# Retiming the first sequence's start-up schedule: next-sequence load, token sums and mixing steps

A Trainium2 kernel in Tile, reviewed for correctness before it was run.

## The reference

~~~python
import numpy as np
import jax
import jax.numpy as jnp
def _softmax(x, axis=-1):
    return jax.nn.softmax(x, axis=axis)
def _gelu(x):
    return jax.nn.gelu(x, approximate=True)
def _silu(x):
    return jax.nn.silu(x)
def _sigmoid(x):
    return jax.nn.sigmoid(x)
def _layernorm(x, axis=-1, eps=1e-05):
    m = jnp.mean(x, axis=axis, keepdims=True)
    v = jnp.var(x, axis=axis, keepdims=True)
    return (x - m) / jnp.sqrt(v + eps)
def _scatter_add(tgt, idx, src, axis=0):
    return tgt.at[idx].add(src)
def _segment_sum(src, seg, n):
    return jax.ops.segment_sum(src, seg, n)
kernel_name = 'mk_prb_d1_jaxref_r4_004917'
def setup_inputs(seed: int=0):
    np.random.seed(seed)
    _w = jnp.asarray
    def _L0_attn_setup():
        import jax, jax.numpy as jnp
        from jax import lax
        import numpy as np
        DIM = 256
        HID = 384
        K = 4
        C_CONST = 8.0
        def _hawk_forward(x, Wg, Wi, conv_w, conv_b, lru_Wi, lru_bi, lru_Wg, lru_bg, lam, Wo):
            H = Wg.shape[0]
            k = conv_w.shape[-1]
            gate = jnp.einsum('bsd,hd->bsh', x, Wg)
            u = jnp.einsum('bsd,hd->bsh', x, Wi)
            y = lax.conv_general_dilated(u.transpose(0, 2, 1), conv_w, window_strides=(1,), padding=[(k - 1, 0)], dimension_numbers=('NCH', 'OIH', 'NCH'), feature_group_count=H) + conv_b[None, :, None]
            y = y.transpose(0, 2, 1)
            ig = jax.nn.sigmoid(jnp.einsum('bsh,gh->bsg', y, lru_Wi) + lru_bi)
            rg = jax.nn.sigmoid(jnp.einsum('bsh,gh->bsg', y, lru_Wg) + lru_bg)
            alpha = jnp.exp(-C_CONST * jax.nn.softplus(lam) * rg)
            beta = jnp.sqrt(1.0 - alpha ** 2 + 1e-06)
            xbeta = beta * ig * y
            def combine(c1, c2):
                a1, b1 = c1
                a2, b2 = c2
                return (a1 * a2, a2 * b1 + b2)
            _, h = lax.associative_scan(combine, (alpha, xbeta), axis=1)
            return jnp.einsum('bsh,dh->bsd', jax.nn.gelu(gate, approximate=False) * h, Wo)
        key = jax.random.key(seed)
        ks = jax.random.split(key, 12)
        d, h = (DIM, HID)
        x = jax.random.normal(ks[0], (4, 1024, d), dtype=jnp.float32)
        Wg = jax.random.normal(ks[1], (h, d), dtype=jnp.float32) * d ** (-0.5)
        Wi = jax.random.normal(ks[2], (h, d), dtype=jnp.float32) * d ** (-0.5)
        conv_w = jax.random.normal(ks[3], (h, 1, K), dtype=jnp.float32) * (1.0 / K) ** 0.5
        conv_b = jax.random.normal(ks[4], (h,), dtype=jnp.float32) * 0.02
        lru_Wi = jax.random.normal(ks[5], (h, h), dtype=jnp.float32) * h ** (-0.5)
        lru_bi = jnp.zeros((h,), dtype=jnp.float32)
        lru_Wg = jax.random.normal(ks[6], (h, h), dtype=jnp.float32) * h ** (-0.5)
        lru_bg = jnp.zeros((h,), dtype=jnp.float32)
        lam = jnp.linspace(-4.323, -9.0, h, dtype=jnp.float32)
        Wo = jax.random.normal(ks[7], (d, h), dtype=jnp.float32) * h ** (-0.5)
        return {'x': x, 'Wg': Wg, 'Wi': Wi, 'conv_w': conv_w, 'conv_b': conv_b, 'lru_Wi': lru_Wi, 'lru_bi': lru_bi, 'lru_Wg': lru_Wg, 'lru_bg': lru_bg, 'lam': lam, 'Wo': Wo}
    _L0_attn_in = _L0_attn_setup()
    def _L0_ffn_setup():
        import jax, jax.numpy as jnp
        import numpy as np
        DIM = 256
        def _reference_tuple_inner(x, W_r, W_k, W_v, mu_r, mu_k):
            B, T, C = x.shape
            x_prev = jnp.concatenate([jnp.zeros((B, 1, C), x.dtype), x[:, :-1, :]], axis=1)
            xr = mu_r * x + (1.0 - mu_r) * x_prev
            xk = mu_k * x + (1.0 - mu_k) * x_prev
            r = jax.nn.sigmoid(jnp.einsum('btc,dc->btd', xr, W_r))
            k = jnp.einsum('btc,dc->btd', xk, W_k)
            k_act = jnp.square(jax.nn.relu(k))
            out = r * jnp.einsum('btc,dc->btd', k_act, W_v)
            new_state = x[:, -1, :]
            return (out, new_state)
        key = jax.random.key(seed)
        ks = jax.random.split(key, 6)
        B, T, C = (8, 512, DIM)
        x = jax.random.normal(ks[0], (B, T, C), dtype=jnp.float32)
        s = 1.0 / np.sqrt(C)
        W_r = jax.random.uniform(ks[1], (C, C), jnp.float32, -s, s)
        W_k = jax.random.uniform(ks[2], (C, C), jnp.float32, -s, s)
        W_v = jax.random.uniform(ks[3], (C, C), jnp.float32, -s, s)
        mu_r = jax.random.uniform(ks[4], (C,), jnp.float32)
        mu_k = jax.random.uniform(ks[5], (C,), jnp.float32)
        return {'x': x, 'W_r': W_r, 'W_k': W_k, 'W_v': W_v, 'mu_r': mu_r, 'mu_k': mu_k}
    _L0_ffn_in = _L0_ffn_setup()
    _d = {'L0_attn_x': _L0_attn_in['x'], 'L0_attn_Wg': _L0_attn_in['Wg'], 'L0_attn_Wi': _L0_attn_in['Wi'], 'L0_attn_conv_w': _L0_attn_in['conv_w'], 'L0_attn_conv_b': _L0_attn_in['conv_b'], 'L0_attn_lru_Wi': _L0_attn_in['lru_Wi'], 'L0_attn_lru_bi': _L0_attn_in['lru_bi'], 'L0_attn_lru_Wg': _L0_attn_in['lru_Wg'], 'L0_attn_lru_bg': _L0_attn_in['lru_bg'], 'L0_attn_lam': _L0_attn_in['lam'], 'L0_attn_Wo': _L0_attn_in['Wo'], 'L0_ffn_W_r': _L0_ffn_in['W_r'], 'L0_ffn_W_k': _L0_ffn_in['W_k'], 'L0_ffn_W_v': _L0_ffn_in['W_v'], 'L0_ffn_mu_r': _L0_ffn_in['mu_r'], 'L0_ffn_mu_k': _L0_ffn_in['mu_k']}
    _x0 = _d['L0_attn_x']
    _d['L0_attn_x'] = jax.random.normal(jax.random.fold_in(jax.random.key(seed), 1), (8, 1024, 256), dtype=_x0.dtype)
    del _x0
    return _d
def reference(L0_attn_x, L0_attn_Wg, L0_attn_Wi, L0_attn_conv_w, L0_attn_conv_b, L0_attn_lru_Wi, L0_attn_lru_bi, L0_attn_lru_Wg, L0_attn_lru_bg, L0_attn_lam, L0_attn_Wo, L0_ffn_W_r, L0_ffn_W_k, L0_ffn_W_v, L0_ffn_mu_r, L0_ffn_mu_k):
    def _L0_attn_ref(x, Wg, Wi, conv_w, conv_b, lru_Wi, lru_bi, lru_Wg, lru_bg, lam, Wo):
        import jax, jax.numpy as jnp
        from jax import lax
        import numpy as np
        DIM = 256
        HID = 384
        K = 4
        C_CONST = 8.0
        def _hawk_forward(x, Wg, Wi, conv_w, conv_b, lru_Wi, lru_bi, lru_Wg, lru_bg, lam, Wo):
            H = Wg.shape[0]
            k = conv_w.shape[-1]
            gate = jnp.einsum('bsd,hd->bsh', x, Wg)
            u = jnp.einsum('bsd,hd->bsh', x, Wi)
            y = lax.conv_general_dilated(u.transpose(0, 2, 1), conv_w, window_strides=(1,), padding=[(k - 1, 0)], dimension_numbers=('NCH', 'OIH', 'NCH'), feature_group_count=H) + conv_b[None, :, None]
            y = y.transpose(0, 2, 1)
            ig = jax.nn.sigmoid(jnp.einsum('bsh,gh->bsg', y, lru_Wi) + lru_bi)
            rg = jax.nn.sigmoid(jnp.einsum('bsh,gh->bsg', y, lru_Wg) + lru_bg)
            alpha = jnp.exp(-C_CONST * jax.nn.softplus(lam) * rg)
            beta = jnp.sqrt(1.0 - alpha ** 2 + 1e-06)
            xbeta = beta * ig * y
            def combine(c1, c2):
                a1, b1 = c1
                a2, b2 = c2
                return (a1 * a2, a2 * b1 + b2)
            _, h = lax.associative_scan(combine, (alpha, xbeta), axis=1)
            return jnp.einsum('bsh,dh->bsd', jax.nn.gelu(gate, approximate=False) * h, Wo)
        return _hawk_forward(x, Wg, Wi, conv_w, conv_b, lru_Wi, lru_bi, lru_Wg, lru_bg, lam, Wo)
    def _L0_ffn_ref(x, W_r, W_k, W_v, mu_r, mu_k):
        import jax, jax.numpy as jnp
        import numpy as np
        DIM = 256
        def _reference_tuple_inner(x, W_r, W_k, W_v, mu_r, mu_k):
            B, T, C = x.shape
            x_prev = jnp.concatenate([jnp.zeros((B, 1, C), x.dtype), x[:, :-1, :]], axis=1)
            xr = mu_r * x + (1.0 - mu_r) * x_prev
            xk = mu_k * x + (1.0 - mu_k) * x_prev
            r = jax.nn.sigmoid(jnp.einsum('btc,dc->btd', xr, W_r))
            k = jnp.einsum('btc,dc->btd', xk, W_k)
            k_act = jnp.square(jax.nn.relu(k))
            out = r * jnp.einsum('btc,dc->btd', k_act, W_v)
            new_state = x[:, -1, :]
            return (out, new_state)
        return _reference_tuple_inner(x, W_r, W_k, W_v, mu_r, mu_k)[0]
    x = L0_attn_x
    xn = _layernorm(x, axis=-1)
    x = x + _L0_attn_ref(xn, L0_attn_Wg, L0_attn_Wi, L0_attn_conv_w, L0_attn_conv_b, L0_attn_lru_Wi, L0_attn_lru_bi, L0_attn_lru_Wg, L0_attn_lru_bg, L0_attn_lam, L0_attn_Wo) + _L0_ffn_ref(xn, L0_ffn_W_r, L0_ffn_W_k, L0_ffn_W_v, L0_ffn_mu_r, L0_ffn_mu_k)
    return x
_drawn_inputs = setup_inputs
def setup_inputs(seed=0):
    import zlib
    import numpy as np
    out = dict(_drawn_inputs(seed))
    spreads = {'L0_attn_lru_bi': (0.0, 0.662), 'L0_attn_lru_bg': (0.0, 0.8)}
    factors = {'L0_ffn_W_r': 3.364, 'L0_ffn_mu_r': 6.77}
    for name, (base, spread) in spreads.items():
        noise = np.random.default_rng([zlib.crc32(name.encode()), seed]).standard_normal(out[name].shape)
        drawn = base * np.exp(spread * noise) if base else spread * noise
        out[name] = jnp.asarray(drawn.astype(out[name].dtype))
    for name, factor in factors.items():
        out[name] = (out[name] * factor).astype(out[name].dtype)
    return out
~~~

## The kernel before

This version read memory that it had not written, or went out of bounds:

~~~text
RuntimeError: Attempt to read data for sbuf tensor xnT_76 (id: 21) accessed memory that's uninitialized
~~~

~~~python
from contextlib import ExitStack
import concourse.bass as bass
import concourse.tile as tile
from concourse import mybir
from concourse._compat import with_exitstack
from concourse.masks import make_identity
F32 = mybir.dt.float32
AF = mybir.ActivationFunctionType
ALU = mybir.AluOpType
P = 128
NT = 512
BLOCK = 32
X0 = BLOCK
K = 4
LN_EPS = 1e-5
BETA_EPS = 1e-6
HC = 3
DC = 2
COL_CONV_W = 0
COL_CONV_B = COL_CONV_W + K * HC
COL_BI = COL_CONV_B + HC
COL_BG = COL_BI + HC
COL_LAM = COL_BG + HC
COL_MU_R = COL_LAM + HC
COL_MU_K = COL_MU_R + DC
COLS = COL_MU_K + DC
PLACES = {
    "first": {
    },
    "second": {
    },
    "middle": {
    },
    "last": {
    },
}
@with_exitstack
def kernel_body(
    ctx: ExitStack,
    tc: tile.TileContext,
    x: bass.AP,
    params: bass.AP,
    w_g: bass.AP,
    w_i: bass.AP,
    lru_wi: bass.AP,
    lru_wg: bass.AP,
    w_o: bass.AP,
    w_r: bass.AP,
    w_k: bass.AP,
    w_v: bass.AP,
    out: bass.AP,
):
    nc = tc.nc
    B, S, D = x.shape
    TT = S // P
    HALVES = [slice(h * NT, (h + 1) * NT) for h in range(2)]
    assert S == 2 * NT
    const = ctx.enter_context(tc.tile_pool(name="const", bufs=1))
    psum = ctx.enter_context(tc.tile_pool(name="psum", bufs=1, space=bass.MemoryType.PSUM))
    def fixed(name, shape, dtype=F32):
        return const.tile([P] + shape, dtype, tag=name, name=name)
    par = fixed("par", [COLS])
    half_b = fixed("half_b", [2 * HC])
    mu_rest = fixed("mu_rest", [2 * DC])
    ident = fixed("ident", [P])
    ln_eps = fixed("ln_eps", [1])
    beta_eps = fixed("beta_eps", [1])
    xt = fixed("xt", [TT, D])
    sides = [fixed(f"side{n}", [TT, D]) for n in range(2)]
    mvs = [fixed(f"mv{n}", [TT, nc.vector.BN_AGGR_DIM]) for n in range(3)]
    st = fixed("st", [TT, nc.vector.BN_STATS_DIM])
    stds = [fixed(f"std{n}", [TT]) for n in range(2)]
    xnT = fixed("xnT", [DC, X0 + S])
    mixes = {"k": fixed("xk", [DC, S]), "r": fixed("xr", [DC, S])}
    u = fixed("u", [HC, S + K - 1])
    y = fixed("y", [HC, S])
    gs = [fixed(f"g{n}", [HC, S]) for n in range(2)]
    tr, ti, q = fixed("tr", [HC, S]), fixed("ti", [HC, S]), fixed("q", [HC, S])
    xsum = fixed("xsum", [4, NT])
    ysum = fixed("ysum", [4, NT])
    r_parts = [fixed(f"rsum{n}", [NT]) for n in range(3)]
    def sums_for(which, s):
        if which == "r":
            own = list(r_parts)
        else:
            home = {"x": xsum, "y": ysum, "v": xsum, "k": sides[s % 2], "o": tr}[which]
            home = home if which in "xyv" else home.rearrange("p a b -> p (a b)")
            own = [home[:, i, :] if which in "xyv" else home[:, i * NT : (i + 1) * NT] for i in range(4)]
        if which in "kr":
            own = [own[0], mixes[which][:, 0, HALVES[1]], own[1], own[2]]
        return own
    def halves_for(which, s):
        if which == "x":
            return lambda c, h: xnT[:, c, X0 + h * NT : X0 + (h + 1) * NT]
        tile = {"y": y, "k": mixes["k"], "r": mixes["r"], "o": gs[s % 2]}.get(which)
        if which == "v":
            tile = key_home(s)
        return lambda c, h: tile[:, c, HALVES[h]]
    def key_home(s):
        home = ysum.rearrange("p a b -> p (a b)") if s < B - 1 else xt.rearrange("p t d -> p (t d)")
        return home.rearrange("p (c s) -> p c s", s=S)
    fives = [fixed(f"five{n}", [NT]) for n in range(3)]
    banks = [psum.tile([P, NT], F32, tag=f"bank{n}", name=f"bank{n}") for n in range(8)]
    warm = fives[0].bitcast(mybir.dt.bfloat16)[:, 0:NT]
    free = list(range(8))
    five_next = [0]
    def take():
        return free.pop(0)
    def give(b):
        free.append(b)
    def column(c):
        return par[:, c : c + 1]
    def load_weight(engine, name, src):
        family, first = ROWS[name]
        engine.dma_start(families[family][:, :, first * P : first * P + src.shape[2]], src)
    rate = fixed("rate", [HC])
    def decay_rate():
        lam = par[:, COL_LAM : COL_LAM + HC]
        e, z, z2, s, sp = (fixed(f"sp_{n}", [HC]) for n in ("e", "z", "z2", "s", "sp"))
        scalar, vector = nc.scalar.activation, nc.vector
        yield lambda: scalar(e, lam, AF.Abs)
        yield lambda: scalar(e, e, AF.Exp, scale=-1.0)
        yield lambda: vector.tensor_scalar(z, e, 2.0, None, ALU.add)
        yield lambda: vector.reciprocal(z, z)
        yield lambda: vector.tensor_tensor(z, z, e, ALU.mult)
        yield lambda: vector.tensor_tensor(z2, z, z, ALU.mult)
        yield lambda: vector.tensor_scalar(s, z2, 1.0 / 19.0, None, ALU.mult)
        for n in range(17, 1, -2):
            yield lambda n=n: vector.scalar_tensor_tensor(s, s, 1.0 / n, z2, ALU.add, ALU.mult)
        yield lambda: vector.scalar_tensor_tensor(s, s, 1.0, z, ALU.add, ALU.mult)
        yield lambda: vector.tensor_scalar(sp, lam, 0.0, None, ALU.max)
        yield lambda: vector.scalar_tensor_tensor(sp, s, 2.0, sp, ALU.mult, ALU.add)
        yield lambda: vector.tensor_scalar(rate, sp, -4.0, None, ALU.mult)
    ROWS = {"i": ("u", 0), "g": ("u", HC), "lg": ("l", 0), "li": ("l", HC), **{n: (n, 0) for n in "krvo"}}
    families = {
        "u": fixed("w_u", [DC, 2 * HC * P]),
        "l": fixed("w_l", [HC, 2 * HC * P]),
        **{n: fixed(f"w_{n}", [DC, D]) for n in "krv"},
        "o": fixed("w_o", [HC, D]),
    }
    sums = {n: fixed(f"sum_{n}", [4, HC if n in "ul" else 1, P]) for n in families}
    def block(family, row, c):
        return families[family][:, c, row * P : (row + 1) * P]
    def rows_of(pair, apart):
        return (pair, pair + HC) if apart else (2 * pair, 2 * pair + 1)
    def halve(name):
        nc.gpsimd.tensor_scalar(families[name], families[name], 0.5, None, ALU.mult)
    def weight_sums(family, apart=False):
        order = "p c (r n m) -> p c r n m" if apart else "p c (n r m) -> p c r n m"
        pairs = families[family].rearrange(order, r=2, m=P)
        s = sums[family]
        a11, a12, a21, a22 = (pairs[:, c, r, :, :] for r in range(2) for c in range(2))
        nc.gpsimd.tensor_tensor(s[:, 0], a21, a22, ALU.add)
        nc.gpsimd.tensor_tensor(s[:, 1], s[:, 0], a11, ALU.subtract)
        nc.gpsimd.tensor_tensor(s[:, 2], a11, a21, ALU.subtract)
        nc.gpsimd.tensor_tensor(s[:, 3], a12, s[:, 1], ALU.subtract)
    def product(b, weight, tokens, start=False):
        nc.tensor.matmul(banks[b], weight, tokens, start=start, stop=True, skip_group_check=True)
    def product_by_token(b, weight, tokens, start=False):
        for j in range(4):
            p = slice(j * P, (j + 1) * P)
            nc.tensor.matmul(
                banks[b][:, p],
                tokens[:, p],
                weight,
                start=start and j == 0,
                stop=True,
                skip_group_check=True,
            )
    def four_tiles(ap):
        return ap.rearrange("p (j d) -> p j d", j=4)
    steps = []
    clock = [0.0]
    places = {}
    base = [0.0]
    era = ["early"]
    def at(t, f, *args, of=""):
        shown = args[1:] if f.__code__.co_varnames[:1] == ("s",) else args
        shown = ["LR"[a.start // NT] if isinstance(a, slice) else str(a) for a in shown]
        name = " ".join([of or era[0], f.__name__, *shown]).strip()
        if name in places:
            t = base[0] + places[name]
        steps.append((t, len(steps), f, args, name))
    def pe(f, *args, length=1):
        steps.append((clock[0], len(steps), f, args, ""))
        clock[0] += length
    def now():
        return clock[0]
    class Group:
        def __init__(self, name, family, pair, rows, chunk, tsum, out, third=None, by_token=False, finish=True):
            self.finish = finish and not third
            self.rows, self.by_token = rows, by_token
            self.product = product_by_token if by_token else product
            self.view = four_tiles if by_token else lambda ap: ap
            self.name, self.family, self.pair, self.chunk, self.tsum = name, family, pair, chunk, tsum
            self.out, self.third = out, third
            self.bank = {}
        def at(self, t, f, *args):
            at(t, f, *args, of=self.name)
        def step(self, n):
            T, chunk, third = self.tsum, self.chunk, self.third
            S = [sums[self.family][:, i, self.pair, :] for i in range(4)]
            def A(r, c):
                return block(self.family, self.rows[r], c)
            bank = self.bank
            extra = 1 if third else 0
            def into(key, lhsT, rhs, new=False):
                if new:
                    bank[key] = take()
                self.product(bank[key], lhsT, rhs, start=new)
            def seed():
                bank["B"] = take()
                nc.scalar.copy(banks[bank["B"]], banks[bank["A"]])
            def five():
                self.five = fives[five_next[0] % 3]
                five_next[0] += 1
                nc.scalar.copy(self.five, banks[bank["C"]])
            def fork_c():
                nc.vector.tensor_tensor(banks[bank["C"]], banks[bank["B"]], self.five, ALU.add)
            def fork_d():
                if third:
                    bank["D"] = take()
                    self.d = self.view(banks[bank["D"]])
                else:
                    self.d = self.out(1, 1, None, self.view(self.five))
                nc.vector.tensor_tensor(
                    self.d, self.view(banks[bank["B"]]), self.view(self.five), ALU.add
                )
            def late():
                self.out(1, 1, self.d, self.d)
            def evict(key, r, h):
                self.out(r, h, self.view(banks[bank[key]]))
                give(bank[key])
            t = now()
            if n == 1:
                pe(into, "A", A(0, 0), chunk(0, 0), True)
                pe(into, "C", S[0], T[0], True)
                self.at(t + 1.1, seed)
                self.at(t + 2.1, five)
            elif n == 2:
                pe(into, "A", A(0, 1), chunk(1, 0))
                if third:
                    pe(into, "A", A(0, 2), third(0))
                pe(into, "B", S[1], T[2])
                self.at(t + 1.1 + extra, evict, "A", 0, 0)
                self.at(now() + 0.1, fork_c)
            elif n == 3:
                pe(into, "B", S[2], T[1])
                pe(into, "C", S[3], chunk(1, 1))
                if third:
                    pe(into, "C", A(0, 2), third(1))
                self.at(t + 1.1, fork_d)
                self.at(now() + 0.1, evict, "C", 0, 1)
                if self.finish:
                    self.at(t + 2.0, late)
            elif n == 4:
                pe(into, "B", A(1, 1), T[3])
                if third:
                    pe(into, "B", A(1, 2), third(0))
                self.at(now() + 0.1, evict, "B", 1, 0)
            else:
                pe(into, "D", A(1, 2), third(1))
                self.at(now() + 0.1, evict, "D", 1, 1)
    def plain(name, family, pair, chunk, chunks, out):
        def one(r, h):
            b = held[r, h] = take()
            for c in range(chunks):
                product(b, block(family, 2 * pair + r, c), chunk(c, h), start=(c == 0))
        def evict(r, h):
            b = held.pop((r, h))
            out(r, h, banks[b])
            give(b)
        held = {}
        for h in range(2):
            for r in range(2):
                pe(one, r, h, length=chunks)
                at(now() + 0.1, evict, r, h, of=name)
    def plain_quarters(name, family, pair, out):
        def quarter(r, f):
            h, n = divmod(f, 2)
            if n == 0:
                held[r, h] = take()
            p = slice(n * NT // 2, (n + 1) * NT // 2)
            for c in range(DC):
                nc.tensor.matmul(
                    banks[held[r, h]][:, p],
                    block(family, 2 * pair + r, c),
                    xnT[:, c, X0 + f * NT // 2 : X0 + (f + 1) * NT // 2],
                    start=(n == 0 and c == 0),
                    stop=True,
                    skip_group_check=True,
                )
        def evict(r, h):
            b = held.pop((r, h))
            out(r, h, banks[b])
            give(b)
        def step(f, r):
            pe(quarter, r, f)
            if f % 2:
                at(now() + 0.1, evict, r, f // 2, of=name)
        held = {}
        return step
    def u_out(s):
        g = gs[s % 2]
        def place(gi, r, h, src, spare=None):
            m = (2 * gi + r) % HC
            if 2 * gi + r < HC:
                dst = u[:, m, K - 1 + h * NT : K - 1 + (h + 1) * NT]
                if src is not None and spare is None:
                    nc.scalar.copy(dst, src)
            else:
                dst = g[:, m, HALVES[h]]
                if src is not None:
                    nc.scalar.activation(dst, src, AF.Gelu)
            return dst
        return place
    def l_out(row, h, src):
        m = row % HC
        dst, b = (tr, HC) if row < HC else (ti, 0)
        nc.scalar.activation(
            dst[:, m, HALVES[h]], src, AF.Tanh, bias=half_b[:, b + m : b + m + 1], scale=0.5
        )
    def u_group(s, gi):
        place = u_out(s)
        return Group(
            f"u{gi}",
            "u",
            gi,
            rows_of(gi, False),
            halves_for("x", s),
            sums_for("x", s),
            lambda *args: place(gi, *args),
            finish=2 * gi + 1 >= HC,
        )
    def l_group(s, gi):
        rows = rows_of(gi, s == B - 1)
        return Group(
            f"{'own ' if s == B - 1 else ''}l{gi}",
            "l",
            gi,
            rows,
            halves_for("y", s),
            sums_for("y", s),
            lambda r, h, src: l_out(rows[r], h, src),
            third=lambda h: y[:, 2, HALVES[h]],
        )
    def k_group(s):
        ka = key_home(s)
        done = [0, 0]
        def place(r, h, src, spare=None):
            dst = ka[:, r, HALVES[h]]
            if src is not None:
                nc.scalar.activation(dst, src, AF.Relu)
                done[h] += 1
                if done[h] == 2:
                    nc.scalar.activation(ka[:, :, HALVES[h]], ka[:, :, HALVES[h]], AF.Square)
            return dst
        return Group("k", "k", 0, (0, 1), halves_for("k", s), sums_for("k", s), place)
    def quadrant(s, r, h):
        return sides[s % 2][:, 4 * h : 4 * h + 4, r * P : (r + 1) * P]
    def r_group(s):
        def place(r, h, src, spare=None):
            dst = quadrant(s, r, h)
            if src is not None:
                nc.scalar.activation(dst, src, AF.Tanh, scale=0.5)
            return dst
        return Group("r", "r", 0, (0, 1), halves_for("r", s), sums_for("r", s), place, by_token=True)
    def v_group(s):
        def place(r, h, src, spare=None):
            if src is None:
                return spare
            o = quadrant(s, r, h)
            nc.vector.scalar_tensor_tensor(o, o, 1.0, src, ALU.add, ALU.mult)
        return Group("v", "v", 0, (0, 1), halves_for("v", s), sums_for("v", s), place, by_token=True)
    def o_group(s):
        done = [0, 0]
        def place(r, h, src):
            o = quadrant(s, r, h)
            nc.vector.tensor_tensor(o, o, src, ALU.add)
            done[h] += 1
            if done[h] == 2:
                nc.sync.dma_start(out_rows(s, 4 * h, 4), sides[s % 2][:, 4 * h : 4 * h + 4, :])
        half = halves_for("o", s)
        return Group(
            "o", "o", 0, (0, 1), half, sums_for("o", s), place, third=lambda h: half(2, h), by_token=True
        )
    def load(s, t, n):
        nc.sync.dma_start(
            xt[:, t : t + n, :],
            x[s, t * P : (t + n) * P, :].rearrange("(t p) d -> p t d", p=P),
        )
    def load_for_squares(s):
        n = P // BLOCK
        for i in range(n):
            rows = x[s, i * S // n : (i + 1) * S // n, :].rearrange("(t c) d -> c t d", c=BLOCK)
            nc.sync.dma_start(xt[i * BLOCK : (i + 1) * BLOCK], rows)
    def stats(s, t, n):
        for a in range(t, t + n):
            nc.vector.bn_stats(st[:, a, :], xt[:, a, :])
        for a in range(t, t + n):
            nc.vector.bn_aggr(mvs[s % 3][:, a, :], st[:, a, :])
    def deviation(s, t=0, n=TT):
        nc.scalar.activation(
            stds[s % 2][:, t : t + n], mvs[s % 3][:, t : t + n, 1], AF.Sqrt, bias=ln_eps
        )
    def inverse(s, t, n):
        r, m = stds[s % 2][:, t : t + n], mvs[s % 3][:, t : t + n, 0]
        nc.vector.reciprocal(r, r)
        nc.vector.scalar_tensor_tensor(m, m, -1.0, r, ALU.mult, ALU.mult)
    def normalize(s, t, n, engine=None):
        for a in range(t, t + n):
            xa = xt[:, a, :]
            r, m = stds[s % 2][:, a : a + 1], mvs[s % 3][:, a, 0:1]
            if engine is nc.vector:
                nc.vector.tensor_scalar(xa, xa, r, m, ALU.mult, ALU.add)
            else:
                nc.scalar.activation(xa, xa, AF.Identity, bias=m, scale=r)
    def transposes(s, c, h):
        b = take()
        for t in range(4):
            nc.tensor.matmul(
                banks[b][:, t * P : (t + 1) * P],
                xt[:, 4 * h + t, c * P : (c + 1) * P],
                ident,
                is_transpose=True,
                start=(t == 0),
                stop=True,
                skip_group_check=True,
            )
        tbank[s, c, h] = b
    tbank = {}
    def put_transposed(s, c, h, engine=None):
        b = tbank.pop((s, c, h))
        dst = xnT[:, c, X0 + h * NT : X0 + (h + 1) * NT]
        if engine is nc.vector:
            nc.vector.tensor_copy(dst, banks[b])
        else:
            nc.scalar.copy(dst, banks[b])
        give(b)
    def squares(s, t):
        src = xt[:, t : t + 4, :].rearrange("p t (k e) -> p t k e", e=BLOCK)
        dst = turned_home()[:, :, t : t + 4, :].rearrange("p k t e -> p t k e")
        nc.vector.transpose(dst, src)
    def turned_home():
        flat = mixes["k"].rearrange("p a b -> p (a b)")
        return flat.rearrange("p (k t e) -> p k t e", t=TT, e=BLOCK)
    def spread(s, i, j):
        n = P // BLOCK
        src = turned_home()[i * BLOCK : (i + 1) * BLOCK].rearrange("c (k j) t e -> c k j (t e)", k=DC)[:, :, j]
        dst = xnT[j * BLOCK : (j + 1) * BLOCK, :, X0 + i * S // n : X0 + (i + 1) * S // n]
        nc.sync.dma_start(dst, src)
    def token_sum(s, which, i):
        dst, half = sums_for(which, s), halves_for(which, s)
        o, a, b = (
            (0, half(0, 1), half(0, 0)),
            (2, half(1, 1), dst[0]),
            (1, half(1, 1), half(0, 1)),
            (3, half(1, 0), dst[2]),
        )[i]
        nc.gpsimd.tensor_tensor(dst[o], a, b, ALU.subtract)
    def token_sums(t, s, which):
        for i in range(4):
            at(t + i / 10, token_sum, s, which, i)
    MU = {"k": COL_MU_K, "r": COL_MU_R}
    def mix_before(which, c):
        n = MU[which] - COL_MU_R + c
        nc.scalar.activation(
            mixes[which][:, c, :], xnT[:, c, X0 - 1 : X0 - 1 + S], AF.Copy, scale=mu_rest[:, n : n + 1]
        )
    def mix(which, c):
        dst = mixes[which][:, c, :]
        nc.vector.scalar_tensor_tensor(
            dst, xnT[:, c, X0 : X0 + S], column(MU[which] + c), dst, ALU.mult, ALU.add
        )
    def by_token(w, lhs, t, chunks, b=None):
        if b is None:
            b = take()
        for j in range(2):
            for c in chunks:
                nc.tensor.matmul(
                    banks[b][:, j * D : (j + 1) * D],
                    lhs[:, c, (t + j) * P : (t + j + 1) * P],
                    families[w][:, c, :],
                    start=(j == 0 and c == 0),
                    stop=True,
                    skip_group_check=True,
                )
        return b
    token_bank = {}
    def two_tiles(b):
        return banks[b].rearrange("p (j d) -> p j d", j=2)
    def v_product(s, t):
        token_bank["v", t] = by_token("v", key_home(s), t, range(DC))
    def value(s, t):
        b = token_bank.pop(("v", t))
        o = sides[s % 2][:, t : t + 2, :]
        nc.vector.scalar_tensor_tensor(o, o, 1.0, two_tiles(b), ALU.add, ALU.mult)
        give(b)
    def add_x(s):
        rows = x[s].rearrange("(t p) d -> p t d", p=P)
        nc.gpsimd.dma_start(sides[s % 2], rows, accum_op=ALU.add)
    def o_product(s, t, chunks=range(HC)):
        token_bank["o", s, t] = by_token("o", gs[s % 2], t, chunks, token_bank.get(("o", s, t)))
    def add_hawk(s, t, pieces=1):
        b = token_bank.pop(("o", s, t))
        n = 2 // pieces
        for j in range(0, 2, n):
            o = sides[s % 2][:, t + j : t + j + n, :]
            nc.vector.tensor_tensor(o, o, two_tiles(b)[:, j : j + n, :], ALU.add)
            rows = out_rows(s, t + j, n)
            nc.sync.dma_start(rows, o)
        give(b)
    def out_rows(s, t, n):
        return out[s, t * P : (t + n) * P, :].rearrange("(t p) d -> p t d", p=P)
    def conv_first(m):
        nc.scalar.activation(
            y[:, m, :],
            u[:, m, 0:S],
            AF.Identity,
            bias=column(COL_CONV_B + m),
            scale=column(COL_CONV_W + m),
        )
    def conv_rest(m, k):
        nc.vector.scalar_tensor_tensor(
            y[:, m, :],
            u[:, m, k : k + S],
            column(COL_CONV_W + k * HC + m),
            y[:, m, :],
            ALU.mult,
            ALU.add,
        )
    def decay(m):
        r = rate[:, m : m + 1]
        nc.scalar.activation(tr[:, m, :], tr[:, m, :], AF.Exp, bias=r, scale=r)
    def decay_square(m):
        nc.scalar.activation(q[:, m, :], tr[:, m, :], AF.Square)
    def decay_rest(m):
        nc.vector.tensor_scalar(q[:, m, :], q[:, m, :], -1.0, 1.0, ALU.mult, ALU.add)
    def beta(m):
        nc.scalar.activation(q[:, m, :], q[:, m, :], AF.Sqrt, bias=beta_eps)
    def gated_input(m, p=slice(0, S)):
        nc.vector.scalar_tensor_tensor(ti[:, m, p], ti[:, m, p], 1.0, y[:, m, p], ALU.add, ALU.mult)
    def scaled_input(m, p=slice(0, S)):
        nc.vector.scalar_tensor_tensor(ti[:, m, p], ti[:, m, p], 0.5, q[:, m, p], ALU.mult, ALU.mult)
    def recur(m, p=slice(0, S)):
        before = 0.0 if p.start == 0 else q[:, m, p.start - 1 : p.start]
        nc.vector.tensor_tensor_scan(q[:, m, p], tr[:, m, p], ti[:, m, p], before, ALU.mult, ALU.add)
    def gated_state(s, m, p=slice(0, S)):
        g = gs[s % 2]
        nc.vector.tensor_tensor(g[:, m, p], g[:, m, p], q[:, m, p], ALU.mult)
    def tp(s):
        for h in range(2):
            for c in range(DC):
                pe(transposes, s, c, h, length=0.5)
                at(now() + 0.1, put_transposed, s, c, h)
    def turned(t, s):
        for n in range(2):
            at(t + 2 * n, squares, s, 4 * n)
        for i in range(P // BLOCK):
            for j in range(P // BLOCK):
                at(t + 4 + i / 10 + j / 100, spread, s, i, j)
        if s + 1 < B:
            load_next(t + 5, s + 1)
    def load_next(t, s):
        at(t, load_for_squares, s)
        for a in range(TT):
            at(t + 12 + a, stats, s, a, 1)
    def values(s, t):
        pe(v_product, s, t, length=2)
        at(now() + 0.1, value, s, t)
        if t == TT - 2:
            at(now() + 1, add_x, s)
    def outs(s, t, pieces=1, add=0):
        if (s, t) == (B - 1, 0):
            pe(o_product, s, t, range(2), length=2)
            pe(o_product, s, t, range(2, HC))
        else:
            pe(o_product, s, t, length=3)
        at(max(add, now() + 0.1), add_hawk, s, t, pieces)
    def mixing(act, dve, which):
        for c in range(DC):
            at(act + 1.3 * c, mix_before, which, c)
            at(dve + 1.6 * c, mix, which, c)
    def chain(s, b, last):
        if s + 2 < B:
            at(b + 7.2, deviation, s + 2)
            at(b + 10, inverse, s + 2, 0, TT)
        for m in range(HC):
            at(b + [7.3, 8.5, 10.5][m], beta, m)
            at(b + [0.5, 1.7, 7.5][m], gated_input, m)
            at(b + [9, 13.2, 19][m], scaled_input, m)
            for h in range(2):
                at(b + [10.3, 15.2, 20.5][m] + 1.5 * h, recur, m, HALVES[h])
            at(b + (43 + m / 2 if last else 32.6 + m / 2), gated_state, s, m)
    def convolution(act, dve):
        for m in range(HC):
            at(act[m], conv_first, m)
            for k in range(1, K):
                at(dve[m] + 1.5 * (k - 1), conv_rest, m, k)
    def decays(b):
        for m in range(HC):
            at(b + [2.2, 2.3, 5.3][m], decay, m)
            at(b + [4, 6, 7][m], decay_square, m)
            at(b + [9.5, 10.5, 11.5][m], decay_rest, m)
    with tc.manual_schedule():
        nc.vector.memset(warm, 0.0)
        nc.gpsimd.memset(ln_eps, LN_EPS)
        nc.gpsimd.memset(beta_eps, BETA_EPS)
        make_identity(nc, ident)
        for t in range(0, TT, 2):
            load(0, t, 2)
            if t == 2:
                load_weight(nc.scalar, "i", w_i)
                nc.scalar.dma_start(par, params)
                nc.scalar.preload_act_table(AF.Sqrt)
        load_weight(nc.sync, "g", w_g)
        load_weight(nc.sync, "k", w_k)
        load_weight(nc.sync, "r", w_r)
        load_weight(nc.sync, "lg", lru_wg)
        load_weight(nc.sync, "li", lru_wi)
        load_weight(nc.sync, "v", w_v)
        load_weight(nc.sync, "o", w_o)
        nc.gpsimd.memset(xnT[:, :, X0 - 1 : X0], 0.0)
        nc.gpsimd.memset(u[:, :, 0 : K - 1], 0.0)
        def busy(n):
            for _ in range(n):
                b = take()
                nc.tensor.matmul(banks[b], warm[:, 0:P], warm, start=True, stop=True)
                give(b)
        def early_stats(f):
            stats(0, 2 * f, 2)
        def early_deviation(f):
            deviation(0, 2 * f, 2)
        def early_inverse(f):
            inverse(0, 2 * f, 2)
        def early_normalize(f, t):
            normalize(0, 2 * f + t, 1, nc.vector if t else None)
        def early_transposes(f):
            b = tbank["early", f] = take()
            for n in range(4):
                c, t = divmod(n, 2)
                nc.tensor.matmul(
                    banks[b][:, n * P : (n + 1) * P],
                    xt[:, 2 * f + t, c * P : (c + 1) * P],
                    ident,
                    is_transpose=True,
                    start=(n == 0),
                    stop=True,
                    skip_group_check=True,
                )
        def early_put(f):
            b = tbank.pop(("early", f))
            dst = xnT[:, :, X0 + 2 * f * P : X0 + 2 * (f + 1) * P]
            nc.scalar.copy(dst, banks[b].rearrange("p (c s) -> p c s", c=DC))
            give(b)
        def early_ready(t, f):
            at(t, early_stats, f)
            at(t + 0.1, early_deviation, f)
            at(t + 0.2, early_inverse, f)
            for n in range(2):
                at(t + 0.3 + n / 10, early_normalize, f, n)
        def early_turn(f):
            pe(early_transposes, f, length=0.5)
            at(now() + 0.1, early_put, f)
        def parameters():
            nc.vector.tensor_scalar(half_b, par[:, COL_BI : COL_BG + HC], 0.5, None, ALU.mult)
            nc.vector.tensor_scalar(
                mu_rest, par[:, COL_MU_R : COL_MU_K + DC], -1.0, 1.0, ALU.mult, ALU.add
            )
        busy(15)
        for f in range(2):
            early_stats(f)
            early_deviation(f)
            early_inverse(f)
            for n in range(2):
                early_normalize(f, n)
            if f == 0:
                early_transposes(0)
                early_put(0)
                busy(2)
        places.update(PLACES["first"])
        at(0.02, parameters)
        at(1.0, weight_sums, "u")
        early_ready(0.1, 2)
        early_ready(1.8, 3)
        at(4.5, load, 1, 0, TT)
        token_sums(4.05, 0, "x")
        mixing(4.2, 5.5, "k")
        token_sums(9, 0, "k")
        mixing(10, 12, "r")
        token_sums(16, 0, "r")
        at(8, halve, "v")
        at(1.5, weight_sums, "k")
        at(13, weight_sums, "r")
        at(30.0, weight_sums, "l")
        at(40, weight_sums, "v")
        at(41, weight_sums, "o")
        for n, f in enumerate(decay_rate()):
            def constant(n, f=f):
                f()
            at(45.7 + n / 100, constant, n)
        clock[0] = 0.0
        lgs = {}
        era[0] = ""
        for s in range(B):
            b = base[0] = now()
            first, last = s == 0, s == B - 1
            places.clear()
            places.update(PLACES["last" if last else ["first", "second", "middle"][min(s, 2)]])
            us = [u_group(s, n) for n in range(3)]
            ls = [l_group(s, n) for n in range(3)]
            ks, rs, vs = k_group(s), r_group(s), v_group(s)
            if first:
                quarters = plain_quarters("u0_0", "u", 0, us[0].out)
                for f in range(4):
                    quarters(f, 0)
                    if f < 3:
                        early_turn(f + 1)
                    quarters(f, 1)
                us[1].step(1)
                us[2].step(1)
                us[1].step(2)
                us[2].step(2)
                ks.step(1)
                us[1].step(3)
                us[2].step(3)
                ks.step(2)
                rs.step(1)
                us[1].step(4)
                us[2].step(4)
                ks.step(3)
                rs.step(2)
                ks.step(4)
                rs.step(3)
                rs.step(4)
            else:
                before = lgs[s - 1]
                os = o_group(s - 1)
                us[0].step(1)
                before.step(4)
                us[0].step(2)
                before.step(5)
                chain(s - 1, b, last)
                token_sums(b + 12, s, "r")
                us[1].step(1)
                ks.step(1)
                us[0].step(3)
                us[1].step(2)
                ks.step(2)
                us[0].step(4)
                us[2].step(1)
                us[1].step(3)
                ks.step(3)
                us[2].step(2)
                us[1].step(4)
                ks.step(4)
                rs.step(1)
                us[2].step(3)
                rs.step(2)
                us[2].step(4)
                rs.step(3)
            if first:
                convolution((8.2, 9.5, 20.3), (14.2, 20.2, 25.2))
                for t in range(TT):
                    at(b + 31 + t / 100, stats, 1, t, 1, of="second")
                at(b + 33, deviation, 1)
                at(b + 34, inverse, 1, 0, TT)
            else:
                start = b + 28
                convolution((b + 22, b + 25, b + 28), (start, start + 4.5, start + 9))
            if not last:
                for t in range(TT):
                    at(b + (36 if first else 20) + t, normalize, s + 1, t, 1)
                if not first:
                    turned(b + 28, s + 1)
            if first:
                for t in range(0, TT, 2):
                    values(s, t)
                token_sums(now() - 0.1, s, "y")
                ls[0].step(1)
                ls[0].step(2)
                ls[1].step(1)
            elif not last:
                token_sums(b + 36.5, s, "v")
                vs.step(1)
                rs.step(4)
                vs.step(2)
                token_sums(b + 41.5, s - 1, "o")
                os.step(1)
                vs.step(3)
                os.step(2)
                vs.step(4)
                at(now() + 1, add_x, s)
                token_sums(now() + 1.1, s, "y")
                os.step(3)
                ls[0].step(1)
                os.step(4)
                ls[0].step(2)
                os.step(5)
                ls[1].step(1)
            if not last:
                if first:
                    ls[0].step(3)
                    tp(1)
                    load_next(now() + 1, 2)
                late = 1.5
                token_sums(now() + late, s + 1, "x")
                mixing(now() + late + 0.5, now() + late + 3.5, "k")
                token_sums(now() + late + 6.7, s + 1, "k")
                mixing(now() + late + 3.1, now() + late + 6.7, "r")
                if not first:
                    ls[0].step(3)
                ls[0].step(4)
                ls[1].step(2)
                ls[0].step(5)
                decays(now())
                ls[2].step(1)
                ls[1].step(3)
                ls[2].step(2)
                ls[1].step(4)
                ls[1].step(5)
                ls[2].step(3)
                lgs[s] = ls[2]
            else:
                token_sums(b + 36.5, s, "v")
                vs.step(1)
                rs.step(4)
                vs.step(2)
                at(b + 8, weight_sums, "l", True)
                token_sums(now(), s, "y")
                ls[0].step(1)
                vs.step(3)
                ls[0].step(2)
                vs.step(4)
                at(now() + 1, add_x, s)
                ls[1].step(1)
                ls[0].step(3)
                ls[0].step(4)
                ls[1].step(2)
                ls[0].step(5)
                d = now()
                ls[2].step(1)
                ls[1].step(3)
                ls[1].step(4)
                ls[1].step(5)
                ls[2].step(2)
                outs(s - 1, 0)
                ls[2].step(3)
                ls[2].step(4)
                ls[2].step(5)
                e = now()
                outs(s - 1, 2, add=e + 6)
                outs(s - 1, 4, add=e + 7)
                outs(s - 1, 6, add=e + 8)
                era[0] = "own"
                for t in range(0, TT, 2):
                    outs(s, t, 2)
                L, R = HALVES
                at(d - 4, decay, 0)
                at(d - 3, decay_square, 0)
                at(d - 2, decay_rest, 0)
                at(d + 8, decay, 1)
                at(d + 8.1, decay_square, 1)
                at(d + 8.5, decay_rest, 1)
                at(d + 10.2, beta, 0)
                at(d + 10.3, beta, 1)
                at(d + 17.2, decay, 2)
                at(d + 17.3, decay_square, 2)
                at(e - 1.5, decay_rest, 2)
                at(e + 0.2, beta, 2)
                at(d + 1.2, gated_input, 0)
                at(d + 11.3, scaled_input, 0)
                at(d + 15.16, recur, 0, L)
                at(d + 15.17, recur, 0, R)
                at(e + 0.4, gated_state, s, 0, L)
                at(e + 0.5, gated_state, s, 1, L)
                at(e + 2.0, gated_state, s, 0, R)
                at(e + 2.1, gated_state, s, 1, R)
                at(d + 9, gated_input, 1)
                at(d + 15.4, scaled_input, 1)
                at(d + 15.5, recur, 1)
                at(e - 0.5, gated_input, 2, L)
                at(e + 1.7, gated_input, 2, R)
                for p, t in ((L, 1.4), (R, 4.4)):
                    at(e + t, scaled_input, 2, p)
                    at(e + t + 0.1, recur, 2, p)
                    at(e + t + 0.2, gated_state, s, 2, p)
        for _, _, f, args, _ in sorted(steps, key=lambda e: e[:2]):
            f(*args)
_OUTS = [((8, 1024, 256), "float32")]
def kernel(**inputs):
    import numpy as _np
    import concourse.bacc as _bacc
    import concourse.tile as _tile
    from concourse import mybir as _mybir
    from concourse.bass_utils import run_bass_kernel_spmd as _run
    given = {k: _np.asarray(v) for k, v in inputs.items()}
    def transposed(w):
        w = w.T
        return _np.ascontiguousarray(w.reshape(-1, P, w.shape[1]).transpose(1, 0, 2))
    def columns(v):
        return v.reshape(-1, P).T
    attn = {k[len("L0_attn_") :]: v for k, v in given.items() if k.startswith("L0_attn_")}
    ffn = {k[len("L0_ffn_") :]: v for k, v in given.items() if k.startswith("L0_ffn_")}
    params = _np.concatenate(
        [columns(attn["conv_w"][:, 0, k]) for k in range(K)]
        + [columns(attn[n]) for n in ("conv_b", "lru_bi", "lru_bg", "lam")]
        + [columns(ffn[n]) for n in ("mu_r", "mu_k")],
        axis=1,
    )
    laid = {
        "x": attn["x"],
        "params": params,
        "w_g": transposed(attn["Wg"]),
        "w_i": transposed(attn["Wi"]),
        "lru_wi": transposed(attn["lru_Wi"]),
        "lru_wg": transposed(attn["lru_Wg"]),
        "w_o": transposed(attn["Wo"]),
        "w_r": transposed(ffn["W_r"]),
        "w_k": transposed(ffn["W_k"]),
        "w_v": transposed(ffn["W_v"]),
    }
    nc = _bacc.Bacc("TRN2", target_bir_lowering=False, num_devices=1)
    arrays, args = {}, []
    for name, a in laid.items():
        a = _np.ascontiguousarray(a)
        arrays[f"in_{name}_dram"] = a
        args.append(nc.dram_tensor(f"in_{name}_dram", a.shape, _mybir.dt.from_np(a.dtype), kind="ExternalInput").ap())
    for i, (shape, dtype) in enumerate(_OUTS):
        dt = _mybir.dt.from_np(_np.dtype(dtype))
        args.append(nc.dram_tensor(f"out_{i}_dram", shape, dt, kind="ExternalOutput").ap())
    with _tile.TileContext(nc) as tc:
        kernel_body(tc, *args)
    r = _run(nc, [arrays], core_ids=[0])
    got = tuple(r.results[0][f"out_{i}_dram"] for i in range(len(_OUTS)))
    return got[0]
~~~

## The change

The kernel fixes its instruction order by giving every step a time and issuing the steps in sorted order. The change moves the first sequence's load of the next x, its token sums and its key and receptance mixing to later times. They then follow the last early transpose and its copy into `xnT`, so the token differences read a complete normalized, transposed sequence. The later token sums shift along with their producers and stay ahead of the groups that use them.

~~~diff
--- before.py
+++ after.py
@@ -682,14 +682,14 @@
         at(0.02, parameters)
         at(1.0, weight_sums, "u")
         early_ready(0.1, 2)
         early_ready(1.8, 3)
-        at(4.5, load, 1, 0, TT)
-        token_sums(4.05, 0, "x")
-        mixing(4.2, 5.5, "k")
-        token_sums(9, 0, "k")
-        mixing(10, 12, "r")
-        token_sums(16, 0, "r")
+        at(6.8, load, 1, 0, TT)
+        token_sums(6.7, 0, "x")
+        mixing(6.8, 8.1, "k")
+        token_sums(11.6, 0, "k")
+        mixing(12.6, 14.6, "r")
+        token_sums(17.5, 0, "r")
         at(8, halve, "v")
         at(1.5, weight_sums, "k")
         at(13, weight_sums, "r")
         at(30.0, weight_sums, "l")
~~~

## The check

The check is the build for the chip, then a run in the instruction-level simulator with its race detector on. The run must end, and the outputs must be finite and agree with the reference within bounds. The ways it can end:

A. it passes
B. a data race: two accesses to the same memory (SBUF, PSUM or DRAM) that nothing orders, a PSUM bank conflict among them
C. a semaphore race: a wait that different increments can meet, or an increment or clear that is not ordered with a wait and can change what the wait sees
D. deadlock or hang: instructions wait on each other for ever, whether the build finds the cycle, the simulator stops, or the run times out
E. NaN or inf turns up in an output or on the way
F. wrong values: finite, but they differ from the reference by more than the check allows
G. a read of memory that was never written or still holds another tile's data, or an access out of bounds
H. the build refuses the kernel: no space, an operand or instruction that the hardware rules do not allow, or a check of the builder such as low-precision accumulation
I. the chip stops the program with an error

## The review, before the run

Program order here is `sorted(steps, key=lambda e: e[:2])`. `PLACES` is empty, so no time is overridden. Dependencies follow program order, so a read sorted ahead of its producing write stays ahead of it. Each producer time therefore has to be compared with its consumer times.

**Clock of sequence 0.** Each `quarter` has length 1 and each `early_transposes` 0.5.
- `quarter(0,0)` 0.0, transposes(1) 1.0, put(1) 1.6, `quarter(1,0)` 1.5.
- `quarter(0,1)` 2.5, evict(0,0) 3.6, transposes(2) 3.5, put(2) 4.1, `quarter(1,1)` 4.0, evict(1,0) 5.1.
- `quarter(0,2)` 5.0, transposes(3) 6.0, put(3) 6.6, `quarter(1,2)` 6.5.
- `quarter(0,3)` 7.5, evict(0,1) 8.6, `quarter(1,3)` 8.5, evict(1,1) 9.6.
- `us[1].step(1)` then starts at 9.5.

**The reported fault.** `token_sums(4.05, 0, "x")` read half 1 of `xnT` before put(2) at 4.1 and put(3) at 6.6. At 6.7 it follows both, so that fault is closed.

**The moved lines.**
- `at(6.8, load, 1, 0, TT)` overwrites `xt` after transposes(3) at 6.0. The old 4.5 would have destroyed the last tiles. Safe.
- Key mixing: `mix_before` at 6.8 and 8.1, `mix` at 8.1 and 9.7, and token sums from 11.6. `ks.step(1)` is at 17.5. Safe.
- Receptance mixing: the last `mix` is at 16.2, token sums run from 17.5, and `rs.step(1)` is at 25.5. Safe.
- x sums end at 7.0, and their first matmul is at 10.5. Safe.
- `mu_rest` comes from `parameters` at 0.02, and column `X0 - 1` is memset. Safe.

**Reuse of buffers.**
- Key sums live in `sides[0]`. The last one, `T[3]`, is read at 33.5, before the receptance output reaches that quadrant at 35.6.
- `T[1]` overwrites `mixes["k"][:, 0, HALVES[1]]`, and no product reads chunk(0,1).
- `fives` rotate by three. u1's is last read at 20.6 and reused at 27.6.

**PSUM.** Bank allocation follows the sorted order, and no moved step takes a bank, so it matches the version that already built. Seeded accumulation into B needs set written bits, because ScalarE writes do not set them (the Trainium skill, "PSUM — Partial Sum Buffer"). The 15 `busy` matmuls write all eight banks at full width with `start=True`, and later users refill the columns they clear.

**Least trusted place: the first convolution.** `convolution((8.2, 9.5, 20.3), (14.2, 20.2, 25.2))` still uses absolute times. `conv_first(m)` reads `u[:, m, 0:S]`, which is 3 zero columns plus tokens 0 to 1020, so it needs both halves of the row.
- m=0: the read is at 8.2. Half 1 of row 0 is written by evict(0,1) at 8.6. Only columns 0 to 514 exist, and 515 to 1023 have never been written.
- m=1: the read is at 9.5. Evict(1,1) is at 9.6, so half 1 is missing again.
- m=2: the read is at 20.3. Row 2, half 1 comes from u1's `evict "C" 0 1`. `us[1].step(3)` starts at 19.5 and ends at 21.5, so that evict is at 21.6. It is missing too.

Without the three 0.5-long transposes in the PE stream, every evict would come 1.5 earlier, at 7.1, 8.1 and 20.1, and all three reads would be legal. The convolution times look like they belong to that shorter clock, and the change does not move them.

Nothing else fills `u`. Its only other write is the memset of columns 0 to K-2, and its tile is a fixed single buffer first used in this sequence. The read therefore reaches never-written SBUF, which the simulator refuses. It is the same class of fault as before, on `u` instead of `xnT`. It comes early on ScalarE, before any output is stored, so wrong values cannot show first.

Races, semaphores and hangs: the order is explicit, synchronization is generated from it, and no slot rotates. No new operand forms appear.

Chances: A 2%, B 1%, C 0.5%, D 0.5%, E 1%, F 2%, G 92%, H 0.5%, I 0.5%.

Forecast: G

## The result

The version read memory that it had not written, or went out of bounds.

~~~text
RuntimeError: Attempt to read data for sbuf tensor u_79 (id: 24) accessed memory that's partially uninitialized
~~~

## The repair

A later version passed the same check. Against the failing version:

~~~diff
--- before.py
+++ after.py
@@ -760,17 +760,17 @@
                 us[2].step(4)
                 rs.step(3)
             if first:
-                convolution((8.2, 9.5, 20.3), (14.2, 20.2, 25.2))
+                convolution((9.7, 11, 21.8), (15.7, 21.7, 26.7))
                 for t in range(TT):
-                    at(b + 31 + t / 100, stats, 1, t, 1, of="second")
-                at(b + 33, deviation, 1)
-                at(b + 34, inverse, 1, 0, TT)
+                    at(b + 32 + t / 100, stats, 1, t, 1, of="second")
+                at(b + 34, deviation, 1)
+                at(b + 35, inverse, 1, 0, TT)
             else:
                 start = b + 28
                 convolution((b + 22, b + 25, b + 28), (start, start + 4.5, start + 9))
             if not last:
                 for t in range(TT):
-                    at(b + (36 if first else 20) + t, normalize, s + 1, t, 1)
+                    at(b + (37 if first else 20) + t, normalize, s + 1, t, 1)
                 if not first:
                     turned(b + 28, s + 1)
             if first:
~~~

## Which parts matter

Each of these was run through the same check:

- only the part of the repair at lines 763 to 767 (from `convolution((8.2, 9.5, 20.3), (14.2, 20.2, 25.2))`) of the failing version: passed the check
- only the part of the repair at lines 773 to 773 (from `at(b + (36 if first else 20) + t, normalize, s + 1, t, 1)`) of the failing version: read memory that it had not written, or went out of bounds, as before

## Why

**The fault.** The read that comes too early is made by `conv_first`, and its time is set by `convolution((8.2, 9.5, 20.3), (14.2, 20.2, 25.2))` in the `if first:` branch. `conv_first(m)` reads `u[:, m, 0:S]`. Besides the three zeroed columns, that range holds tokens 0 to 1020, so both 512-token halves of row m must already be written.

The code is emitted in the order of `sorted(steps, key=lambda e: e[:2])`. A step with a smaller time is issued first, and no dependency can make it wait for a write issued after it. Every entry of `PLACES` is an empty dict, so no time is overridden.

**The arithmetic.** In the first sequence each `quarter` adds 1 to the clock and each of three `early_transposes` adds 0.5. Each eviction in the table is placed at `now() + 0.1`.

| row of `u` | `conv_first` reads at | second half is written at |
|---|---|---|
| 0 | 8.2 | 8.6, u0_0 `evict` (0, 1) |
| 1 | 9.5 | 9.6, u0_0 `evict` (1, 1) |
| 2 | 20.3 | 21.6, u1 `evict` of "C" (0, 1), after `us[1].step(3)` ends at 21.5 |

Each read finds the first half and not the second. For row 0, columns 0 to 514 exist (3 zeros and 512 tokens) and columns 515 to 1023 do not. That fits "partially uninitialized" on `u_79`.

All these reads and writes of `u` are ScalarE instructions, and row 0 is the first in order, so `conv_first(0)` should be the one refused. The message does not name the instruction.

**Relation to the change under review.** The change moves only `at` steps, and those do not advance the clock. By the same arithmetic the convolution reads were already too early in the version before. There, a read of `xnT` was refused first; by the order of the code it was that of the token sums at 4.05, though the message does not name the instruction. The retimed lines cured that fault and are unchanged in the passing version.

**The repair.** The line that removes the fault is `convolution((9.7, 11, 21.8), (15.7, 21.7, 26.7))`. Every time moves by 1.5: 9.7 is after 8.6, 11 is after 9.6, and 21.8 is after 21.6. Each read is now issued after the write it needs, so the dependency is a true read-after-write. This is a cure, and the check then passed in full, outputs included.

The runs of parts decide the rest:
- The part with the convolution, `stats`, `deviation` and `inverse` lines passed alone.
- The `normalize` line alone failed as before, so it is neither needed nor sufficient.

Within the passing part, `stats`, `deviation` and `inverse` work on `xt`, `st`, `mvs` and `stds`, never on `u`. They keep their order among themselves when moved by 1. By reading, they have nothing to do with the fault.

The convolution line alone was not run. Nor was a version that moves only the three `conv_first` times and leaves the VectorE times. By reading, the latter would keep 14.2 after 9.7, 20.2 after 11 and 25.2 after 21.8.

## On a chip

By the code, yes: the first tap of the convolution would use whatever bytes the second half of each `u` row held, and the first sequence's later tokens would come out wrong through the gates and the scan. What those bytes would be is not shown, no chip run is shown, and nothing shown says that the chip would raise an error.

## The review in hindsight

The review forecast G and named the tensor, the three reads and the writes they preceded.

The deciding step was to build the first sequence's PE clock with the three 0.5-long transposes included and compare it with the absolute convolution times in the `if first:` branch, which the change left alone. "m=0: the read is at 8.2. Half 1 of row 0 is written by evict(0,1) at 8.6." settles it.

The review also noted that the three evictions would come 1.5 earlier without those transposes. The repair moves all six convolution times by exactly 1.5, which agrees with that reading. No step in the review turned out wrong in the runs shown.

## What to carry to other kernels

Where a kernel orders its work by hand-set times, compare each absolute time with the computed time of every write it depends on, over the full range that the read covers. Do this for the lines a change leaves alone as well. Each failing run shown ended at one refused read, so curing it can uncover another of the same kind: here `xnT` first, then `u`. When one consumer must move to wait for a producer, test every other consumer timed against the same clock.
